# Re-scheduling the WKV scan pieces in the expert loop with two exponent buffers, and re-splitting the reloads and residual adds in the tail

A Trainium2 kernel in raw Bass, reviewed for correctness before it was run.

## The reference

~~~python
import numpy as np
import jax
import jax.numpy as jnp
def _softmax(x, axis=-1):
    return jax.nn.softmax(x, axis=axis)
def _gelu(x):
    return jax.nn.gelu(x, approximate=True)
def _silu(x):
    return jax.nn.silu(x)
def _sigmoid(x):
    return jax.nn.sigmoid(x)
def _layernorm(x, axis=-1, eps=1e-05):
    m = jnp.mean(x, axis=axis, keepdims=True)
    v = jnp.var(x, axis=axis, keepdims=True)
    return (x - m) / jnp.sqrt(v + eps)
def _scatter_add(tgt, idx, src, axis=0):
    return tgt.at[idx].add(src)
def _segment_sum(src, seg, n):
    return jax.ops.segment_sum(src, seg, n)
kernel_name = 'mk_recurrent_d1_jaxref_r8_defa77'
def setup_inputs(seed: int=0):
    np.random.seed(seed)
    _w = jnp.asarray
    def _L0_attn_setup():
        import jax, jax.numpy as jnp
        import numpy as np
        NEG_INF = -1e+38
        def _wkv_scan(time_decay, time_first, key, value):
            B, S, D = key.shape
            w = -jnp.exp(time_decay)
            def step(carry, kv):
                num, den, mx = carry
                k, v = kv
                m_out = jnp.maximum(mx, k + time_first)
                e1 = jnp.exp(mx - m_out)
                e2 = jnp.exp(k + time_first - m_out)
                out = (e1 * num + e2 * v) / (e1 * den + e2)
                m_new = jnp.maximum(mx + w, k)
                e1 = jnp.exp(mx + w - m_new)
                e2 = jnp.exp(k - m_new)
                return ((e1 * num + e2 * v, e1 * den + e2, m_new), out)
            init = (jnp.zeros((B, D), jnp.float32), jnp.zeros((B, D), jnp.float32), jnp.full((B, D), NEG_INF, jnp.float32))
            kv = (jnp.moveaxis(key, 1, 0), jnp.moveaxis(value, 1, 0))
            _, out = jax.lax.scan(step, init, kv)
            return jnp.moveaxis(out, 0, 1)
        key = jax.random.key(seed)
        ks = jax.random.split(key, 10)
        B, S, H = (4, 256, 256)
        D = H
        return {'hidden': jax.random.normal(ks[0], (B, S, H), jnp.float32), 'time_decay': jax.random.normal(ks[1], (D,), jnp.float32), 'time_first': jax.random.normal(ks[2], (D,), jnp.float32), 'time_mix_key': jax.random.uniform(ks[3], (1, 1, H), jnp.float32), 'time_mix_value': jax.random.uniform(ks[4], (1, 1, H), jnp.float32), 'time_mix_receptance': jax.random.uniform(ks[5], (1, 1, H), jnp.float32), 'Wk': jax.random.normal(ks[6], (D, H), jnp.float32) / np.sqrt(H), 'Wv': jax.random.normal(ks[7], (D, H), jnp.float32) / np.sqrt(H), 'Wr': jax.random.normal(ks[8], (D, H), jnp.float32) / np.sqrt(H), 'Wo': jax.random.normal(ks[9], (H, D), jnp.float32) / np.sqrt(D)}
    _L0_attn_in = _L0_attn_setup()
    def _L0_ffn_setup():
        import jax, jax.numpy as jnp
        import numpy as np
        D_MODEL = 256
        FFN_HIDDEN = 256
        N_EXPERTS = 16
        TOP_K = 4
        key = jax.random.key(seed)
        k1, k2, k3, k4, k5 = jax.random.split(key, 5)
        scale = 1.0 / np.sqrt(D_MODEL)
        x = jax.random.normal(k1, (2, 512, D_MODEL), dtype=jnp.float32)
        w_router = jax.random.normal(k2, (N_EXPERTS, D_MODEL), dtype=jnp.float32) * scale
        w_gate = jax.random.normal(k3, (N_EXPERTS, D_MODEL, FFN_HIDDEN), dtype=jnp.float32) * scale
        w_up = jax.random.normal(k4, (N_EXPERTS, D_MODEL, FFN_HIDDEN), dtype=jnp.float32) * scale
        w_down = jax.random.normal(k5, (N_EXPERTS, FFN_HIDDEN, D_MODEL), dtype=jnp.float32) * (1.0 / np.sqrt(FFN_HIDDEN))
        return {'x': x, 'w_router': w_router, 'w_gate': w_gate, 'w_up': w_up, 'w_down': w_down}
    _L0_ffn_in = _L0_ffn_setup()
    _d = {'L0_attn_hidden': _L0_attn_in['hidden'], 'L0_attn_time_decay': _L0_attn_in['time_decay'], 'L0_attn_time_first': _L0_attn_in['time_first'], 'L0_attn_time_mix_key': _L0_attn_in['time_mix_key'], 'L0_attn_time_mix_value': _L0_attn_in['time_mix_value'], 'L0_attn_time_mix_receptance': _L0_attn_in['time_mix_receptance'], 'L0_attn_Wk': _L0_attn_in['Wk'], 'L0_attn_Wv': _L0_attn_in['Wv'], 'L0_attn_Wr': _L0_attn_in['Wr'], 'L0_attn_Wo': _L0_attn_in['Wo'], 'L0_ffn_w_router': _L0_ffn_in['w_router'], 'L0_ffn_w_gate': _L0_ffn_in['w_gate'], 'L0_ffn_w_up': _L0_ffn_in['w_up'], 'L0_ffn_w_down': _L0_ffn_in['w_down']}
    _x0 = _d['L0_attn_hidden']
    _d['L0_attn_hidden'] = jax.random.normal(jax.random.fold_in(jax.random.key(seed), 1), (4, 512, 256), dtype=_x0.dtype)
    del _x0
    return _d
def reference(L0_attn_hidden, L0_attn_time_decay, L0_attn_time_first, L0_attn_time_mix_key, L0_attn_time_mix_value, L0_attn_time_mix_receptance, L0_attn_Wk, L0_attn_Wv, L0_attn_Wr, L0_attn_Wo, L0_ffn_w_router, L0_ffn_w_gate, L0_ffn_w_up, L0_ffn_w_down):
    def _L0_attn_ref(hidden, time_decay, time_first, time_mix_key, time_mix_value, time_mix_receptance, Wk, Wv, Wr, Wo):
        import jax, jax.numpy as jnp
        import numpy as np
        NEG_INF = -1e+38
        def _wkv_scan(time_decay, time_first, key, value):
            B, S, D = key.shape
            w = -jnp.exp(time_decay)
            def step(carry, kv):
                num, den, mx = carry
                k, v = kv
                m_out = jnp.maximum(mx, k + time_first)
                e1 = jnp.exp(mx - m_out)
                e2 = jnp.exp(k + time_first - m_out)
                out = (e1 * num + e2 * v) / (e1 * den + e2)
                m_new = jnp.maximum(mx + w, k)
                e1 = jnp.exp(mx + w - m_new)
                e2 = jnp.exp(k - m_new)
                return ((e1 * num + e2 * v, e1 * den + e2, m_new), out)
            init = (jnp.zeros((B, D), jnp.float32), jnp.zeros((B, D), jnp.float32), jnp.full((B, D), NEG_INF, jnp.float32))
            kv = (jnp.moveaxis(key, 1, 0), jnp.moveaxis(value, 1, 0))
            _, out = jax.lax.scan(step, init, kv)
            return jnp.moveaxis(out, 0, 1)
        shifted = jnp.pad(hidden, ((0, 0), (1, 0), (0, 0)))[:, :-1]
        xk = hidden * time_mix_key + shifted * (1.0 - time_mix_key)
        xv = hidden * time_mix_value + shifted * (1.0 - time_mix_value)
        xr = hidden * time_mix_receptance + shifted * (1.0 - time_mix_receptance)
        k = jnp.einsum('bsh,dh->bsd', xk, Wk)
        v = jnp.einsum('bsh,dh->bsd', xv, Wv)
        r = jax.nn.sigmoid(jnp.einsum('bsh,dh->bsd', xr, Wr))
        rwkv = _wkv_scan(time_decay, time_first, k, v)
        return jnp.einsum('bsd,hd->bsh', r * rwkv, Wo)
    def _L0_ffn_ref(x, w_router, w_gate, w_up, w_down):
        import jax, jax.numpy as jnp
        import numpy as np
        D_MODEL = 256
        FFN_HIDDEN = 256
        N_EXPERTS = 16
        TOP_K = 4
        B, S, D = x.shape
        xt = x.reshape(-1, D)
        logits = jnp.einsum('td,ed->te', xt, w_router)
        probs = jax.nn.softmax(logits, axis=-1)
        top_w, top_e = jax.lax.top_k(probs, TOP_K)
        top_w = top_w / jnp.sum(jnp.abs(top_w), axis=-1, keepdims=True)
        out = jnp.zeros_like(xt)
        for e in range(N_EXPERTS):
            coeff = jnp.sum(jnp.where(top_e == e, top_w, 0.0), axis=-1)
            h = jax.nn.silu(xt @ w_gate[e]) * (xt @ w_up[e])
            out = out + coeff[:, None] * (h @ w_down[e])
        return out.reshape(B, S, D)
    x = L0_attn_hidden
    xn = _layernorm(x, axis=-1)
    s = _L0_attn_ref(xn, L0_attn_time_decay, L0_attn_time_first, L0_attn_time_mix_key, L0_attn_time_mix_value, L0_attn_time_mix_receptance, L0_attn_Wk, L0_attn_Wv, L0_attn_Wr, L0_attn_Wo)
    g = _silu(_L0_ffn_ref(xn, L0_ffn_w_router, L0_ffn_w_gate, L0_ffn_w_up, L0_ffn_w_down))
    x = x + s * g
    return x
_drawn_inputs = setup_inputs
def setup_inputs(seed=0):
    import zlib
    import numpy as np
    out = dict(_drawn_inputs(seed))
    spreads = {}
    factors = {'L0_attn_time_decay': 3.284,
     'L0_attn_time_first': 3.693,
     'L0_attn_time_mix_key': 5.44,
     'L0_attn_time_mix_value': 3.047,
     'L0_attn_time_mix_receptance': 6.339,
     'L0_attn_Wk': 3.254,
     'L0_attn_Wr': 3.259}
    for name, (base, spread) in spreads.items():
        noise = np.random.default_rng([zlib.crc32(name.encode()), seed]).standard_normal(out[name].shape)
        drawn = base * np.exp(spread * noise) if base else spread * noise
        out[name] = jnp.asarray(drawn.astype(out[name].dtype))
    for name, factor in factors.items():
        out[name] = (out[name] * factor).astype(out[name].dtype)
    return out
~~~

## The kernel before

This version passed the check below.

Parts that the change does not touch are left out, as marked.

~~~python
import concourse.bass as bass
from concourse import mybir
from contextlib import ExitStack
BATCH, SEQ, D = 4, 512, 256
E, TOPK = 16, 4
P = 128
C = D // P
TOK = BATCH * SEQ
T = TOK // P
TB = SEQ // P
ROWS = TOK * TOPK
UNIT = 2 * P
NEED = ROWS // UNIT
FIRST = NEED
PAIRS = E // 2
BLOCKS = -(-(E - 2) // 2)
NP = FIRST + 2 * BLOCKS
NT = 2 * NP
HALF = NEED // (BATCH * C)
KEY = 1 << 14
EXPS_AT = [1, 5, 9, 13, 16, 20, 24, 28]
WKV_SHORT = [13, 28]
WKV_PARTS = ((((0,), (1, 2)), ((), (3,)), ((4,), (5, 6)), ((7,), (8, 9))),
             (((0,), (1, 2)), ((), (3, 4)), ((5, 6), (7, 8, 9))))
LN_EPS = 1e-5
NEG_INF = -1e38
assert NEED % 2 == 0 and HALF == 4 and C == 2
def rwkv_times_moe(nc, x_in, vec_in, wkT_in, wvT_in, wrT_in, woT_in, wrouT_in, wgu_in, wd_in, out):
    f32, i32 = mybir.dt.float32, mybir.dt.int32
    f16 = mybir.dt.float16
    ALU = mybir.AluOpType
    ACT = mybir.ActivationFunctionType
    X = mybir.AxisListType.X
    xn_rows = nc.dram_tensor("xn_rows", [TOK, D], f32, kind="Internal").ap()
    y_rows = nc.dram_tensor("y_rows", [ROWS, D], f32, kind="Internal").ap()
    x_v = x_in.rearrange("b (t p) d -> p b t d", p=P)
    out_order = lambda a: a.rearrange("b (t p) d -> p (b t) d", p=P)
    out_v = out_order(out)
    xn_v = xn_rows.rearrange("(b t p) d -> p b t d", p=P, t=TB)
    y_v = y_rows.rearrange("(s t p) d -> p t s d", p=P, t=T)
    ctx = ExitStack()
    with ctx:
        def sb(name, shape, dt=f32):
            return ctx.enter_context(nc.sbuf_tensor(name, shape, dt))
        def sem(name):
            return ctx.enter_context(nc.semaphore(name))
        wdn = sb("wdn", [P, C, E, D])
        rows = sb("rows", [P, TOPK * T * D])
        y4 = rows[:, :].rearrange("p (s t n) -> p t s n", t=T, s=TOPK)
        wgu = rows[:, (TOPK - 1) * T * D:].rearrange("p (b c n) -> p b c n", b=4, c=C)
        kT = sb("kT", [P, C, TOK])
        vT = sb("vT", [P, C, TOK])
# ... lines 53 to 63 left out
        XG = 4
        LAG = 6
        XNT = C * BATCH * (SEQ + 1)
        MIXN = C * SEQ
        arena = sb("arena", [P, XNT + 6 * MIXN + 3 * C * D])
        at = [0]
        def carve(n):
            at[0] += n
            return arena[:, at[0] - n:at[0]]
        xnT = carve(XNT).rearrange("p (c b s) -> p c b s", c=C, b=BATCH)
        mix = [[carve(MIXN).rearrange("p (c s) -> p c s", c=C) for _ in range(3)] for _ in range(2)]
        wT = [carve(C * D).rearrange("p (c n) -> p c n", c=C) for _ in range(3)]
        at[0] = 0
        xg_own = carve(2 * 2 * D).rearrange("p (b j n) -> p b j n", b=2, j=2)
        xTg = carve(2 * C * UNIT).rearrange("p (b c t) -> p b c t", b=2, c=C)
        sg = carve(2 * C * UNIT).rearrange("p (b n) -> p b n", b=2)
        xg_mid = carve(2 * 2 * D).rearrange("p (b j n) -> p b j n", b=2, j=2)
        hT = carve(2 * C * UNIT).rearrange("p (b h t) -> p b h t", b=2, h=C)
        ysb = carve(2 * 2 * D).rearrange("p (b j n) -> p b j n", b=2, j=2)
        wkv_at = at[0]
        mrun = carve(SEQ + 1)
        num = carve(SEQ + 1)
        den = carve(SEQ + 1)
        args = carve(4 * SEQ).rearrange("p (a s) -> p a s", a=4)
        ta = carve(SEQ)
        tb = carve(SEQ)
        assert at[0] - wkv_at >= T * D
        acc = arena[:, wkv_at:wkv_at + T * D].rearrange("p (t n) -> p t n", t=T)
        xg = [xg_own[:, 0], xg_own[:, 1], xg_mid[:, 0], xg_mid[:, 1]]
        assert len(xg) == XG
        wrou = sb("wrou", [P, C, E])
        x_sb = rT[:, :, :].rearrange("p c (t n) -> p (c t) n", n=D)
        LATE = 7 * D - P // 2
        late = sb("late", [P, LATE])
        lgT = vT[0:E, 1, :].rearrange("e (b s) -> e b s", b=BATCH)
        scr_of, scr_at, scr_end = [rows[:, 0:T * D]], [0], [T * D]
        def scratch(*shape):
            n = 1
# ... lines 102 to 105 left out
            assert scr_at[0] <= scr_end[0]
            if len(shape) == 1:
                return v
            names = "abc"[:len(shape)]
            return v.rearrange(f"p ({' '.join(names)}) -> p {' '.join(names)}", **dict(zip(names, shape)))
        stats = scratch(T, 6)
# ... lines 112 to 134 left out
        ptile, prow = scratch(T * TOPK // 2).bitcast(f16), scratch(T, TOPK)
        val = scratch(2, T)
        iota_row = scratch(P)
        iota16 = scratch(P // 2).bitcast(f16)
        iota_rows16 = scratch(NT // 2).bitcast(f16)
        unmix = scratch(3 * C)
        srow = scratch(TOPK)
        padv = scratch(1)
        padt = scratch(NT)
        e_idx = scratch(2 * LAG).bitcast(i32)
        endi, endp = scratch(TOPK)[0:1].bitcast(i32), scratch(2, TOPK - 1)[0:1].bitcast(i32)
        behind, endf = scratch(TOPK - 1), scratch(TOPK)[0:1]
        dve_slots = lambda t: 2 + t % 2
        RING = 4
        ohA = sb("ohA", [P, RING, TOPK, NT], f16)
        ohB = sb("ohB", [P, RING, TOPK, P], f16)
        late_prod, eqs = (mix[0][w].rearrange("p c (u n) -> p (c u) n", n=TOPK * E) for w in range(2))
        wsel, coef = (mix[0][2][:, 0, n * T * E:(n + 1) * T * E].rearrange("p (t n) -> p t n", t=T) for n in range(2))
        flat_ohA = ohA[:, :, :, :].rearrange("p r s n -> p (r s n)").bitcast(f32)
        signed, token, odd, high = (flat_ohA[:, n * NT:(n + 1) * NT] for n in range(4))
        xre = [kT[:, n % C, (n // C) * SEQ:(n // C + 1) * SEQ].rearrange("p (t n) -> p t n", n=D) for n in range(T // 2)]
        ps = ctx.enter_context(nc.psum_tensor("ps", [P, 8, 512], f32))
        B_XT, B_G, B_HT, B_Y, B_R = 0, 1, 5, 6, 7
        XT_BANK, Y_BANK = [B_XT, B_HT], [B_Y, B_R]
        LAST_Y_BANK = [(Y_BANK[FIRST % 2], B_XT), (Y_BANK[(FIRST - 1) % 2], B_HT)]
        XN_BANK = [(B_XT, B_Y), (B_HT, B_G + 3)]
        S_BANK = [B_G, B_G + 1, B_G + 2, B_G + 3, B_XT, B_HT, B_R, B_Y]
        ADDED, SUMMED, QUARTERS = range(4), range(4, T // 2), 4
        logits = ps[:, B_R, 0:T * E].rearrange("p (t e) -> p t e", t=T)
        LG_BANK = [B_G, B_G + 1, B_G, B_G + 2]
        prefix = ps[:, B_Y, 0:(T + 1) * E].rearrange("p (t e) -> p t e", t=T + 1)
        totals = prefix[:, T, :]
        table = [ps[:, B_HT, 0:NT], ps[:, B_XT, 0:NT]]
        x_in_s = [sem(f"x_in{b}") for b in range(BATCH)]
        route_in, proj_in, wo_in = sem("route_in"), sem("proj_in"), sem("wo_in")
        wgu_loaded, wdn_in = [sem(f"wgu_loaded{i}") for i in range(4)], sem("wdn_in")
        xn_stored = sem("xn_stored")
        consts = sem("consts")
        N_CONSTS = 15
        var_ready, rstd_ready, nbias_ready = sem("var_ready"), sem("rstd_ready"), sem("nbias_ready")
        lg_psum, lg_ready, lg_copied = sem("lg_psum"), sem("lg_ready"), sem("lg_copied")
        unmix_ready, shift_ready = sem("unmix_ready"), sem("shift_ready")
        xn_ready = [sem(f"xn_ready{b}") for b in range(BATCH)]
        xnt_psum, xnt_ready = sem("xnt_psum"), sem("xnt_ready")
        zcol = sem("zcol")
# ... lines 180 to 188 left out
        index_ready, dst_ready = sem("index_ready"), sem("dst_ready")
        pool_turn, ei_ready = sem("pool_turn"), sem("ei_ready")
        xg_in = [sem(f"xg_in{i}") for i in range(XG)]
        y_out = [sem(f"y_out{i}") for i in range(2)]
        xt_psum, xt_ready = sem("xt_psum"), sem("xt_ready")
        ht_psum, ht_ready = sem("ht_psum"), sem("ht_ready")
        gate_psum, up_psum, sg_ready, h_ready = sem("gate_psum"), sem("up_psum"), sem("sg_ready"), sem("h_ready")
        y_psum, y_ready = sem("y_psum"), sem("y_ready")
        last_y_psum, last_y_ready = sem("last_y_psum"), sem("last_y_ready")
        args_ready, exps_ready = sem("args_ready"), sem("exps_ready")
        wkv_ready = sem("wkv_ready")
        dve_step, pool_step = sem("dve_step"), sem("pool_step")
        y_in = [sem(f"y_in{i}") for i in range(TOPK - 2)]
        y_third_in = [sem(f"y_third_in{i}") for i in range(QUARTERS)]
        y_last_in = [sem(f"y_last_in{i}") for i in range(T // 2)]
        xre_in = sem("xre_in")
        acc_ready, silu_ready, s_psum, ffn_times_s, res_ready = (
            sem("acc_ready"), sem("silu_ready"), sem("s_psum"), sem("ffn_times_s"), sem("res_ready"))
        out_stored, out_added, x_in_out = sem("out_stored"), sem("out_added"), sem("x_in_out")
        def wait(eng, s, value):
            if not isinstance(value, int) or value > 0:
                eng.wait_ge(s, value)
        def units_used(eng):
            return (eng.value_load(used[0:1, 0:1], min_val=NEED // 2, max_val=NP // 2),
                    eng.value_load(used[0:1, 1:2], min_val=FIRST - LAG, max_val=NP - LAG))
# ... lines 214 to 221 left out
        def downs(i):
            if i <= PAIRS + 1:
                return [i - 3] if i > 2 else []
            return [i - 3, i - 2] if i == PAIRS + 2 else [i - 2]
        by_tile = lambda a: a.rearrange("p (j n) -> p j n", j=2)
        block = ctx.enter_context(nc.Block())
        @block.sync
        def _(sp):
            for b in range(BATCH):
                sp.dma_start(x_sb[:, b * TB:(b + 1) * TB, :], x_v[:, b]).then_inc(x_in_s[b], 16)
            sp.dma_start(woT[:, :, :], woT_in.rearrange("(c p) n -> p c n", p=P)).then_inc(wo_in, 16)
            for b in range(BATCH):
                sp.wait_ge(xn_ready[b], TB)
                sp.dma_start(xn_v[:, b], x_sb[:, b * TB:(b + 1) * TB, :]).then_inc(xn_stored, 16)
            sp.dma_start(wdn[:, :, :, :].rearrange("p c e n -> p (c e n)"), wd_in).then_inc(wdn_in, 16)
            sp.wait_ge(slots_known, 3)
            def reload(b):
                sp.wait_ge(wkv_ready, C * (b + 1))
                for n in range(C * b, C * (b + 1)):
                    sp.dma_start(xre[n], out_order(x_in)[:, 2 * n:2 * n + 2, :]).then_inc(xre_in, 16)
            reload(0)
            halves = lambda a: a.rearrange("b s d -> (b s) d")[0:len(ADDED) * 2 * P]
            sp.dma_start(halves(out), halves(x_in)).then_inc(x_in_out, 16)
            reload(1)
            reload(2)
            counts = [sp.value_load(slot_done[0:1, n:n + 1], min_val=1, max_val=32 * (NP // 2 + 1))
                      for n in range(2 * (TOPK - 1))]
            scattered = [sp.value_load(used[0:1, 3 + par:4 + par], min_val=32 * (NEED // 2), max_val=32 * (NP // 2 + 1))
                         for par in range(2)]
            for s in range(TOPK - 1):
                if s == TOPK - 2:
                    reload(BATCH - 1)
                for par in range(2):
                    sp.wait_ge(y_out[par], counts[2 * s + par])
                if s < TOPK - 2:
                    sp.dma_start(y4[:, :, s, :], y_v[:, :, s, :]).then_inc(y_in[s], 16)
                else:
                    for q in range(QUARTERS):
                        tt = slice(q * TB, (q + 1) * TB)
                        sp.dma_start(y4[:, tt, s, :], y_v[:, tt, s, :]).then_inc(y_third_in[q], 16)
            sp.wait_ge(last_y_psum, 2 * 2)
            for par in range(2):
                sp.wait_ge(y_out[par], scattered[par])
            for n in range(T // 2):
                sp.dma_start(y4[:, 2 * n:2 * n + 2, TOPK - 1, :], y_v[:, 2 * n:2 * n + 2, TOPK - 1, :]).then_inc(y_last_in[n], 16)
            for n in SUMMED:
                sp.wait_ge(res_ready, n - SUMMED[0] + 1)
                sp.dma_start(out_v[:, 2 * n:2 * n + 2, :], acc[:, 2 * n:2 * n + 2, :]).then_inc(out_stored, 16)
            sp.wait_ge(out_stored, 16 * len(SUMMED))
            sp.wait_ge(out_added, 16 * len(ADDED))
        @block.gpsimd
        def _(pool):
            done = [0]
# ... lines 275 to 297 left out
            pool.wait_ge(consts, N_CONSTS)
            for b in range(BATCH):
                t = slice(b * TB, (b + 1) * TB)
                pool.wait_ge(var_ready, b + 1)
                link(pool.tensor_scalar(veps[:, t], mv[:, t, 1], LN_EPS, None, ALU.add))
                pool.tensor_tensor(rstd[:, t], veps[:, t], mhalf, ALU.pow).then_inc(rstd_ready, 1)
            pool.wait_ge(digits_ready, 1)
            for t in range(T):
                if t >= RING:
                    pool.wait_ge(oh_used, t - RING + 1)
                for s in range(dve_slots(t), TOPK):
                    ins = pool.tensor_scalar(ohB[:, t % RING, s], iota_row, prow[:, t, s:s + 1], val[:, 1 - s % 2, t:t + 1],
                                             ALU.is_equal, ALU.mult)
                ins.then_inc(ohB_ready, 1)
            pool.wait_ge(index_ready, 1)
            pool.wait_ge(xn_stored, 16 * BATCH)
            pool.wait_ge(mix_ready, 2 * 3)
            def wait_alone(s, value):
# ... lines 316 to 337 left out
            for i in range(FIRST):
                if i == 2:
                    pool.wait_ge(mix_ready, BATCH * 3)
                step(i)
            pool.wait_ge(slots_known, 3)
            blocks, low = units_used(pool)
            optional(pool, blocks, step)
            first = pool.value_load(used[0:1, 2:3], min_val=2 * (FIRST - LAG), max_val=2 * (NP - LAG))
            pool.tensor_copy(e_idx[:, :], dst_idx[:, bass.ds(first, 2 * LAG)]).then_inc(ei_ready, 1)
            pool.wait_ge(ei_ready, 1)
            for n in range(LAG - 2):
# ... lines 349 to 361 left out
        def _(act):
# ... lines 363 to 382 left out
            def evac_xnt(b):
                for c in range(C):
                    act.wait_ge(xnt_psum, C * b + c + 1)
                    nc.scalar.copy(xnT[:, c, b, 1:SEQ + 1], ps[:, XN_BANK[b % 2][c], :]).then_inc(xnt_ready, 1)
            def shifted(b, w):
                act.wait_ge(xnt_ready, C * (b + 1))
# ... lines 389 to 397 left out
            act.wait_ge(route_in, 16 * 2)
            nc.scalar.activation(decay[:, :], vec[:, 0:C], ACT.Exp).then_inc(decay_ready, 1)
            normalise(0)
            normalise(1)
# ... lines 402 to 411 left out
            for b in range(BATCH):
                for w in range(3):
                    for c in range(C):
# ... lines 415 to 418 left out
                        if w == 2 and n < 3 * C:
                            act.wait_ge(xn_stored, 16 * BATCH)
                        if w == 2:
                            nc.scalar.activation(dst, src, ACT.Sigmoid).then_inc(proj_out, 1)
                        else:
                            nc.scalar.copy(dst, src).then_inc(proj_out, 1)
                    if b == 0 and w == 0:
                        act.wait_ge(z_ready, 1)
                        nc.scalar.activation(prob, z, ACT.Exp).then_inc(ez_ready, 1)
                    if b + 2 < BATCH:
                        shifted(b + 2, w)
                    if b == 2 and w == 2:
# ... lines 431 to 433 left out
            def next_expert(i, blocks=None):
                if i < FIRST:
                    load_expert(i)
                else:
                    with act.If(blocks > NEED // 2 + (i - FIRST) // 2):
                        load_expert(i)
# ... lines 440 to 443 left out
            def silu(i, par):
                mixed_unit = isinstance(i, int) and i < PAIRS
                act.wait_ge(up_psum if mixed_unit else gate_psum, i + 1)
                wait(act, h_ready, i - 1)
                src = ps[:, B_G + 2 * par:B_G + 2 * par + 2, 0:D] if mixed_unit else ps[:, B_G + 2 * par, :]
                dst = by_tile(sg[:, par]) if mixed_unit else sg[:, par]
                nc.scalar.activation(dst, src, ACT.Silu).then_inc(sg_ready, 1)
            def evac_h(i, par):
                act.wait_ge(ht_psum, i + 1)
                wait(act, y_psum, i - 1)
                nc.scalar.copy(hT[:, par].rearrange("p h t -> p (h t)"), ps[:, Y_BANK[par], :]).then_inc(ht_ready, 1)
            def evac_y(i, par, scattered):
                act.wait_ge(y_psum, i + 1)
                wait(act, y_out[par], scattered)
                nc.scalar.copy(ysb[:, par].rearrange("p j n -> p (j n)"), ps[:, Y_BANK[par], :]).then_inc(y_ready, 1)
            def step(i, blocks=None):
                evac_x(i)
                if i > 0:
                    if i - 1 in EXPS_AT:
                        piece = EXPS_AT.index(i - 1)
                        act.wait_ge(args_ready, piece + 1)
                        nc.scalar.activation(args, args, ACT.Exp).then_inc(exps_ready, 1)
                    silu(i - 1, (i - 1) % 2)
                    if i + 1 < NP:
                        next_expert(i + 1, blocks)
                if i - 2 in range(PAIRS):
                    evac_h(i - 2, i % 2)
                for n in downs(i):
                    evac_y(n, n % 2, 32 * (n // 2))
            for i in range(FIRST - 1):
                step(i)
            act.wait_ge(slots_known, 3)
            blocks, low = units_used(act)
            step(FIRST - 1, blocks)
            optional(act, blocks, lambda i: step(i, blocks))
            silu(low + LAG - 1, (FIRST - 1) % 2)
            for n, (par, column) in enumerate(((FIRST % 2, 5), ((FIRST - 1) % 2, 5))):
# ... lines 481 to 484 left out
            for n in range(T // 2):
                act.wait_ge(acc_ready, n + 1)
                tt = slice(2 * n, 2 * n + 2)
                nc.scalar.activation(acc[:, tt, :], acc[:, tt, :], ACT.Silu).then_inc(silu_ready, 1)
        @block.tensor
        def _(pe):
# ... lines 491 to 503 left out
            def route(b):
                pe.wait_ge(xnt_ready, C * (b + 1))
                if b == 2:
                    pe.wait_ge(lg_ready, 1)
                product(ps[0:E, LG_BANK[b], :], lambda c: wrou[:, c, :], lambda c: xnT[:, c, b, 1:SEQ + 1]).then_inc(lg_psum, 1)
            def logits_back(b):
                pe.wait_ge(lg_ready, b + 1)
# ... lines 511 to 528 left out
            pe.wait_ge(proj_in, 16 * 3)
            def project(b, between=lambda n: None):
                for w in range(3):
                    pe.wait_ge(mix_ready, b * 3 + w + 1)
                    for c in range(C):
                        n = (b * 3 + w) * C + c
                        wait(pe, proj_out, n - 3)
                        product(ps[:, B_G + n % 4, :], lambda h: wT[w][:, h, c * P:(c + 1) * P],
                                lambda h: mix[b % 2][w][:, h, :]).then_inc(proj_psum, 1)
                        between(w * C + c)
            def count_rows(b):
# ... lines 540 to 585 left out
            def gate_up_mixed(i, par):
                pe.wait_ge(xt_ready, i + 1)
                wait(pe, h_ready, i - 1)
                for j, done in ((0, gate_psum), (1, up_psum)):
                    buffer = (2 * i + j) % 4
                    pe.wait_ge(wgu_loaded[buffer], 16 * (i // 2 + 1))
                    product(ps[:, B_G + 2 * par + j, :], lambda c: xTg[:, par, c, j * P:(j + 1) * P],
                            lambda c: wgu[:, buffer, c, :]).then_inc(done, 1)
            def transpose_h(i, par):
                pe.wait_ge(h_ready, i + 1)
# ... lines 596 to 605 left out
            def gate_up(i, par, loads):
# ... lines 607 to 610 left out
                for half, free, done in ((0, sg_ready, gate_psum), (1, h_ready, up_psum)):
                    wait(pe, free, i - 1)
                    for h in range(C):
                        at_n = half * D + h * P
                        ins = product(ps[:, B_G + 2 * par + half, h * UNIT:(h + 1) * UNIT],
                                      lambda c: wgu[:, par, c, at_n:at_n + P],
                                      lambda c: xTg[:, par, c, :])
                    ins.then_inc(done, 1)
            def down_tile(bank, j, par, expert):
                return product(ps[:, bank, j * D:(j + 1) * D], lambda h: hT[:, par, h, j * P:(j + 1) * P],
                               lambda h: wdn[:, h, bass.ds(expert, 1), :].rearrange("p a n -> p (a n)"))
            def down(i, par, expert):
                pe.wait_ge(h_ready, i + 1)
                wait(pe, y_ready, i - 1)
                down_tile(Y_BANK[par], 0, par, expert)
                down_tile(Y_BANK[par], 1, par, expert).then_inc(y_psum, 1)
            def down_last(n, i, par, expert):
                pe.wait_ge(h_ready, i + 1)
                wait(pe, y_ready, i - 1)
                for j in range(2):
                    down_tile(LAST_Y_BANK[n][j], j, par, expert).then_inc(last_y_psum, 1)
            def expert_of(i):
                return pe.value_load(tile_expert[0:1, bass.ds(i, 1)], min_val=0, max_val=E - 1)
            def step(i):
                transpose_x(i)
                if 0 < i <= PAIRS:
                    gate_up_mixed(i - 1, (i - 1) % 2)
                elif i > PAIRS:
                    gate_up(i - 1, (i - 1) % 2, 16 * ((i - 1) // 2 + 1))
                if i - 2 in range(PAIRS):
                    transpose_h(i - 2, i % 2)
                if i == 3:
                    pe.wait_ge(wdn_in, 16)
                for n in downs(i):
                    if n < PAIRS:
                        down_mixed(n, n % 2)
                    else:
                        down(n, n % 2, expert_of(2 * n))
            pe.wait_ge(experts_ready, 1)
            for i in range(FIRST):
                if i == 1:
                    pe.wait_ge(proj_out, BATCH * 3 * C)
                step(i)
            blocks, low = units_used(pe)
            optional(pe, blocks, step)
            gate_up(low + LAG - 1, (FIRST - 1) % 2, 16 * blocks)
            first = pe.value_load(used[0:1, 2:3], min_val=2 * (FIRST - LAG), max_val=2 * (NP - LAG))
            down_last(0, low + LAG - 2, FIRST % 2, expert_of(first + 2 * (LAG - 2)))
            down_last(1, low + LAG - 1, (FIRST - 1) % 2, expert_of(first + 2 * (LAG - 1)))
            pe.wait_ge(wo_in, 16)
            pe.wait_ge(wkv_ready, C * BATCH)
            for n in range(T // 2):
                for m in range(2):
                    if S_BANK[n] in LAST_Y_BANK[m]:
                        pe.wait_ge(last_y_ready, 2 * m + LAST_Y_BANK[m].index(S_BANK[n]) + 1)
                for j in range(2):
                    t = 2 * n + j
                    ins = product(ps[:, S_BANK[n], j * D:(j + 1) * D], lambda c: rT[:, c, t * P:(t + 1) * P],
                                  lambda c: woT[:, c, :])
                ins.then_inc(s_psum, 1)
        @block.vector
        def _(dve):
            V = nc.vector
# ... lines 674 to 682 left out
            V.tensor_scalar(unmix, vec[:, 2 * C:5 * C], -1.0, 1.0, ALU.mult, ALU.add).then_inc(unmix_ready, 1)
            for b in range(BATCH + 1):
                if b < BATCH:
                    dve.wait_ge(x_in_s[b], 16)
                    for t in range(b * TB, (b + 1) * TB):
# ... lines 688 to 716 left out
            def choose(b):
                tt = slice(b * TB, (b + 1) * TB)
                dve.wait_ge(logits_ready, b + 1)
                V.tensor_copy(lg[:, tt], logits[:, tt]).then_inc(lg_copied, 1)
                dve.wait_ge(lg_copied, b + 1)
                for t in range(b * TB, (b + 1) * TB):
# ... lines 723 to 730 left out
                link(V.scalar_tensor_tensor(out=eq[:, tt], in0=pre[:, tt], scalar=float(TOPK), in1=eq[:, tt],
                                            op0=ALU.is_le, op1=ALU.mult))
                V.tensor_tensor(sel[:, tt], gt[:, tt], eq[:, tt], ALU.add).then_inc(sel_ready, 1)
            dve.wait_ge(consts, N_CONSTS)
            dve.wait_ge(decay_ready, 1)
# ... lines 736 to 746 left out
            choose(3)
            dve.wait_ge(sel_ready, BATCH)
            V.tensor_tensor(z, lg, inner(m8[:, :, 0]), ALU.subtract).then_inc(z_ready, 1)
            dve.wait_ge(count_ready, 1)
            link(V.tensor_scalar(ntilei, totals, float(P - 1), None, ALU.add))
# ... lines 752 to 777 left out
            V.tensor_copy(prow, prowi)
            V.tensor_tensor(ptile.rearrange("p (t s) -> p t s", t=T), posi, prowi, ALU.subtract).then_inc(digits_ready, 1)
            eq4 = eqs.rearrange("p t (s e) -> p t s e", s=TOPK)
            by_slot = lambda a: a.unsqueeze(2).to_broadcast([P, T, TOPK, E])
            def row_weights():
                dve.wait_ge(ez_ready, 1)
                dve.wait_ge(proj_psum, (BATCH - 1) * 3 * C)
                V.tensor_reduce(rsum, prob, X, ALU.add)
                link(V.tensor_tensor_scan(flat(slot), flat(keep), flat(sel), 0.0, ALU.mult, ALU.add))
# ... lines 787 to 825 left out
            MIX_AT = {0: (1, 0), 2: (1, 1), 4: (1, 2), 6: (2, 0), 8: (2, 1), 9: (2, 2), 11: (3, 0), 13: (3, 1)}
            for t in range(T):
# ... lines 828 to 833 left out
                if t % 2 == 0:
# ... lines 835 to 837 left out
                    V.tensor_tensor(ohA[:, r:r + 2].rearrange("p r s n -> p (r s) n"),
                                    iota_rows16.unsqueeze(1).to_broadcast([P, 2 * TOPK, NT]),
                                    ptile[:, t * TOPK:(t + 2) * TOPK].unsqueeze(2).to_broadcast([P, 2 * TOPK, NT]),
                                    ALU.is_equal)
                for s in range(dve_slots(t)):
                    ins = V.tensor_scalar(ohB[:, t % RING, s], iota16, prow[:, t, s:s + 1], val[:, 1 - s % 2, t:t + 1],
                                          ALU.is_equal, ALU.mult)
# ... lines 845 to 848 left out
            link(V.tensor_tensor(signed[:, :], signed[:, :], table[1], ALU.add))
            link(V.scalar_tensor_tensor(out=token[:, :], in0=signed[:, :], scalar=-1.0, in1=signed[:, :], op0=ALU.mult, op1=ALU.max))
            link(V.tensor_scalar(dst_idx[:, :], token[:, :], -1.0, None, ALU.add))
            V.tensor_scalar(tok_idx[:, :], dst_idx[:, :], TOK - 1, None, ALU.bitwise_and).then_inc(index_ready, 1)
# ... lines 853 to 864 left out
            def hidden(i, par):
                dve.wait_ge(sg_ready, i + 1)
                dve.wait_ge(up_psum, i + 1)
                wait(dve, y_psum, i - 1)
                V.tensor_tensor(hT[:, par].rearrange("p h t -> p (h t)"), sg[:, par], ps[:, B_G + 2 * par + 1, :],
                                ALU.mult).then_inc(h_ready, 1)
            def wkv(o, c, part):
                piece = o * C + c
                cols = slice(o * SEQ, (o + 1) * SEQ)
                k, v, r = kT[:, c, cols], vT[:, c, cols], rT[:, c, cols]
                w, first = decay[:, c:c + 1], vec[:, C + c:C + c + 1]
                m_old, m_new = mrun[:, 0:SEQ], mrun[:, 1:SEQ + 1]
                e_keep, e_new, o_keep, o_new = (args[:, a, :] for a in range(4))
                H = SEQ // 2
                if part == 0:
                    V.memset(mrun[:, 0:1], NEG_INF)
                    V.memset(num[:, 0:1], 0.0)
                    V.memset(den[:, 0:1], 0.0)
                    link(V.tensor_tensor_scan(m_new, w.to_broadcast([P, SEQ]), k, NEG_INF, ALU.add, ALU.max))
                elif part == 1:
                    V.scalar_tensor_tensor(out=e_keep, in0=m_old, scalar=w, in1=m_new, op0=ALU.add, op1=ALU.subtract)
                    V.tensor_tensor(e_new, k, m_new, ALU.subtract)
                    link(V.scalar_tensor_tensor(out=ta, in0=k, scalar=first, in1=m_old, op0=ALU.add, op1=ALU.max))
                elif part == 2:
                    V.tensor_tensor(o_keep, m_old, ta, ALU.subtract)
                    V.scalar_tensor_tensor(out=o_new, in0=k, scalar=first, in1=ta, op0=ALU.add,
                                           op1=ALU.subtract).then_inc(args_ready, 1)
                elif part == 3:
                    dve.wait_ge(exps_ready, piece + 1)
                    link(V.tensor_tensor(tb, e_new, v, ALU.mult))
                    link(V.tensor_tensor_scan(num[:, 1:SEQ + 1], e_keep, tb, 0.0, ALU.mult, ALU.add))
                elif part == 4:
                    V.tensor_tensor_scan(den[:, 1:SEQ + 1], e_keep, e_new, 0.0, ALU.mult, ALU.add)
                    V.tensor_tensor(ta, o_new, v, ALU.mult)
                    link(V.tensor_tensor(tb, o_keep, num[:, 0:SEQ], ALU.mult))
                elif part == 5:
                    V.tensor_tensor(ta, ta, tb, ALU.add)
                    link(V.tensor_tensor(o_keep, o_keep, den[:, 0:SEQ], ALU.mult))
                elif part == 6:
                    link(V.tensor_tensor(o_keep, o_keep, o_new, ALU.add))
                elif part == 7:
                    V.reciprocal(o_keep[:, 0:H], o_keep[:, 0:H])
                elif part == 8:
                    link(V.reciprocal(o_keep[:, H:SEQ], o_keep[:, H:SEQ]))
                elif part == 9:
                    link(V.tensor_tensor(ta, ta, o_keep, ALU.mult))
                    V.tensor_tensor(r, ta, r, ALU.mult).then_inc(wkv_ready, 1)
                    dve.wait_ge(wkv_ready, piece + 1)
            def step(i):
                piece = max(n for n in range(BATCH * C) if EXPS_AT[n] <= i + 1)
                u = i - EXPS_AT[piece] + 1
                parts = WKV_PARTS[EXPS_AT[piece] in WKV_SHORT][u]
                for part in parts[0]:
                    wkv(piece // C, piece % C, part)
                if i < PAIRS:
                    hidden_mixed(i, i % 2)
                else:
                    hidden(i, i % 2)
                for part in parts[1]:
                    wkv(piece // C, piece % C, part)
            def weighted(n, k):
                for t in (2 * n, 2 * n + 1):
                    if k == 0:
                        ins = V.tensor_scalar(acc[:, t, :], y4[:, t, 0, :], coef4[:, t, 0:1], None, ALU.mult)
                    else:
                        ins = V.scalar_tensor_tensor(out=acc[:, t, :], in0=y4[:, t, k, :], scalar=coef4[:, t, k:k + 1],
                                                     in1=acc[:, t, :], op0=ALU.mult, op1=ALU.add)
                return ins
            def summed(k, groups):
                for n in groups:
                    ins = weighted(n, k)
                link(ins)
            for i in range(FIRST - 2):
                step(i)
            blocks, low = units_used(dve)
            optional(dve, blocks, lambda i: hidden(i - 2, i % 2))
            groups = range(T // 2)
            dve.wait_ge(y_in[0], 16)
            summed(0, groups)
            hidden(low + LAG - 2, FIRST % 2)
            dve.wait_ge(y_in[1], 16)
            summed(1, groups[:6])
            hidden(low + LAG - 1, (FIRST - 1) % 2)
            summed(1, groups[6:])
            for q in range(QUARTERS):
                dve.wait_ge(y_third_in[q], 16)
                summed(2, groups[2 * q:2 * q + 2])
            def gated(n):
                tt = slice(2 * n, 2 * n + 2)
                dve.wait_ge(silu_ready, n + 1)
                dve.wait_ge(s_psum, n + 1)
                V.tensor_tensor(acc[:, tt, :], acc[:, tt, :], ps[:, S_BANK[n], :].rearrange("p (t n) -> p t n", t=2),
                                ALU.mult).then_inc(ffn_times_s, 1)
            def residual(n):
                tt = slice(2 * n, 2 * n + 2)
                dve.wait_ge(ffn_times_s, n + 1)
                V.tensor_tensor(acc[:, tt, :], acc[:, tt, :], xre[n], ALU.add).then_inc(res_ready, 1)
            dve.wait_ge(xre_in, 16 * (T // 2))
            for n in groups:
                dve.wait_ge(y_last_in[n], 16)
                weighted(n, TOPK - 1).then_inc(acc_ready, 1)
                if n > 0:
                    gated(n - 1)
                if n - 2 in SUMMED:
                    residual(n - 2)
            residual(T // 2 - 2)
            gated(T // 2 - 1)
            residual(T // 2 - 1)
def kernel(**inputs):
    import numpy as np
# ... lines 975 to 979 left out
    arrays = {
        "x_in": a["attn_hidden"],
        "vec_in": vecs.reshape(5, C, P).transpose(2, 0, 1).reshape(P, 5 * C),
        "wkT_in": a["attn_Wk"].T, "wvT_in": a["attn_Wv"].T, "wrT_in": a["attn_Wr"].T, "woT_in": a["attn_Wo"].T,
# ... lines 984 to 990 left out
    args = [nc.dram_tensor(k, v.shape, mybir.dt.from_np(v.dtype), kind="ExternalInput").ap() for k, v in arrays.items()]
    out = nc.dram_tensor("out", arrays["x_in"].shape, mybir.dt.float32, kind="ExternalOutput").ap()
    rwkv_times_moe(nc, *args, out)
    r = run_bass_kernel_spmd(nc, [arrays], core_ids=[0])
    return r.results[0]["out"]
~~~

## The change

The change overlaps neighbouring WKV pieces. The exponents of piece p+1 are prepared in a second `args` buffer, held in the idle third slot of `rows`, while piece p is still being finished, and an explicit table `WKV_AT` says which parts follow each unit's `hidden`. The running-max temporary gets its own buffer `tm`, so preparation no longer clobbers `ta`. In the tail, six of the eight output blocks take their residual by accumulating DMA, the second-slot reload is split in two, and only two `xre` blocks are loaded. Some one-hot work moves from Pool to the Vector engine, and the first gate/up product is issued ahead of the second transpose.

~~~diff
--- before.py
+++ after.py
@@ -17,12 +17,16 @@
 NP = FIRST + 2 * BLOCKS
 NT = 2 * NP
 HALF = NEED // (BATCH * C)
 KEY = 1 << 14
-EXPS_AT = [1, 5, 9, 13, 16, 20, 24, 28]
-WKV_SHORT = [13, 28]
-WKV_PARTS = ((((0,), (1, 2)), ((), (3,)), ((4,), (5, 6)), ((7,), (8, 9))),
-             (((0,), (1, 2)), ((), (3, 4)), ((5, 6), (7, 8, 9))))
+EXPS_AT = [2, 4, 8, 11, 15, 19, 22, 26]
+WKV_AT = [((0, 0), (0, 1)), ((0, 2), (1, 0)), ((1, 1), (1, 2), (0, 3)), ((0, 4), (0, 5)), ((0, 6), (0, 7), (0, 8)),
+          ((0, 9), (2, 0), (2, 1)), ((2, 2), (1, 3)), ((1, 4), (1, 5), (1, 6)), ((1, 7), (1, 8), (1, 9)),
+          ((3, 0), (3, 1), (3, 2)), ((2, 3), (2, 4)), ((2, 5), (2, 6), (2, 7)), ((2, 8), (2, 9), (4, 0)),
+          ((4, 1), (4, 2), (3, 3)), ((3, 4), (3, 5)), ((3, 6), (3, 7), (3, 8)), ((3, 9), (5, 0), (5, 1)),
+          ((5, 2), (4, 3)), ((4, 4), (4, 5), (4, 6)), ((4, 7), (4, 8), (4, 9)), ((6, 0), (6, 1), (6, 2)),
+          ((5, 3), (5, 4)), ((5, 5), (5, 6), (5, 7)), ((5, 8), (5, 9), (7, 0)), ((7, 1), (7, 2)), ((6, 3), (6, 4)),
+          ((6, 5), (6, 6), (6, 7), (6, 8)), ((6, 9), (7, 3)), ((7, 4), (7, 5), (7, 6)), ((7, 7), (7, 8), (7, 9))]
 LN_EPS = 1e-5
 NEG_INF = -1e38
 assert NEED % 2 == 0 and HALF == 4 and C == 2
 def rwkv_times_moe(nc, x_in, vec_in, wkT_in, wvT_in, wrT_in, woT_in, wrouT_in, wgu_in, wd_in, out):
@@ -83,9 +87,11 @@
         wkv_at = at[0]
         mrun = carve(SEQ + 1)
         num = carve(SEQ + 1)
         den = carve(SEQ + 1)
-        args = carve(4 * SEQ).rearrange("p (a s) -> p a s", a=4)
+        exponents = [carve(4 * SEQ), rows[:, (TOPK - 2) * T * D:(TOPK - 2) * T * D + 4 * SEQ]]
+        args = [a.rearrange("p (a s) -> p a s", a=4) for a in exponents]
+        tm = carve(SEQ)
         ta = carve(SEQ)
         tb = carve(SEQ)
         assert at[0] - wkv_at >= T * D
         acc = arena[:, wkv_at:wkv_at + T * D].rearrange("p (t n) -> p t n", t=T)
@@ -143,9 +149,9 @@
         padt = scratch(NT)
         e_idx = scratch(2 * LAG).bitcast(i32)
         endi, endp = scratch(TOPK)[0:1].bitcast(i32), scratch(2, TOPK - 1)[0:1].bitcast(i32)
         behind, endf = scratch(TOPK - 1), scratch(TOPK)[0:1]
-        dve_slots = lambda t: 2 + t % 2
+        dve_slots = lambda t: 3 if t % 4 else 2
         RING = 4
         ohA = sb("ohA", [P, RING, TOPK, NT], f16)
         ohB = sb("ohB", [P, RING, TOPK, P], f16)
         late_prod, eqs = (mix[0][w].rearrange("p c (u n) -> p (c u) n", n=TOPK * E) for w in range(2))
@@ -158,9 +164,9 @@
         XT_BANK, Y_BANK = [B_XT, B_HT], [B_Y, B_R]
         LAST_Y_BANK = [(Y_BANK[FIRST % 2], B_XT), (Y_BANK[(FIRST - 1) % 2], B_HT)]
         XN_BANK = [(B_XT, B_Y), (B_HT, B_G + 3)]
         S_BANK = [B_G, B_G + 1, B_G + 2, B_G + 3, B_XT, B_HT, B_R, B_Y]
-        ADDED, SUMMED, QUARTERS = range(4), range(4, T // 2), 4
+        ADDED, SUMMED, QUARTERS = range(6), range(6, T // 2), 4
         logits = ps[:, B_R, 0:T * E].rearrange("p (t e) -> p t e", t=T)
         LG_BANK = [B_G, B_G + 1, B_G, B_G + 2]
         prefix = ps[:, B_Y, 0:(T + 1) * E].rearrange("p (t e) -> p t e", t=T + 1)
         totals = prefix[:, T, :]
@@ -197,9 +203,9 @@
         last_y_psum, last_y_ready = sem("last_y_psum"), sem("last_y_ready")
         args_ready, exps_ready = sem("args_ready"), sem("exps_ready")
         wkv_ready = sem("wkv_ready")
         dve_step, pool_step = sem("dve_step"), sem("pool_step")
-        y_in = [sem(f"y_in{i}") for i in range(TOPK - 2)]
+        y_first_in, y_second_in = sem("y_first_in"), [sem(f"y_second_in{i}") for i in range(2)]
         y_third_in = [sem(f"y_third_in{i}") for i in range(QUARTERS)]
         y_last_in = [sem(f"y_last_in{i}") for i in range(T // 2)]
         xre_in = sem("xre_in")
         acc_ready, silu_ready, s_psum, ffn_times_s, res_ready = (
@@ -234,32 +240,31 @@
                 sp.wait_ge(xn_ready[b], TB)
                 sp.dma_start(xn_v[:, b], x_sb[:, b * TB:(b + 1) * TB, :]).then_inc(xn_stored, 16)
             sp.dma_start(wdn[:, :, :, :].rearrange("p c e n -> p (c e n)"), wd_in).then_inc(wdn_in, 16)
             sp.wait_ge(slots_known, 3)
-            def reload(b):
-                sp.wait_ge(wkv_ready, C * (b + 1))
-                for n in range(C * b, C * (b + 1)):
-                    sp.dma_start(xre[n], out_order(x_in)[:, 2 * n:2 * n + 2, :]).then_inc(xre_in, 16)
-            reload(0)
+            sp.wait_ge(wkv_ready, C)
             halves = lambda a: a.rearrange("b s d -> (b s) d")[0:len(ADDED) * 2 * P]
             sp.dma_start(halves(out), halves(x_in)).then_inc(x_in_out, 16)
-            reload(1)
-            reload(2)
             counts = [sp.value_load(slot_done[0:1, n:n + 1], min_val=1, max_val=32 * (NP // 2 + 1))
                       for n in range(2 * (TOPK - 1))]
             scattered = [sp.value_load(used[0:1, 3 + par:4 + par], min_val=32 * (NEED // 2), max_val=32 * (NP // 2 + 1))
                          for par in range(2)]
             for s in range(TOPK - 1):
-                if s == TOPK - 2:
-                    reload(BATCH - 1)
                 for par in range(2):
                     sp.wait_ge(y_out[par], counts[2 * s + par])
-                if s < TOPK - 2:
-                    sp.dma_start(y4[:, :, s, :], y_v[:, :, s, :]).then_inc(y_in[s], 16)
+                if s == 0:
+                    sp.dma_start(y4[:, :, s, :], y_v[:, :, s, :]).then_inc(y_first_in, 16)
+                elif s == 1:
+                    for q in range(2):
+                        tt = slice(q * T // 2, (q + 1) * T // 2)
+                        sp.dma_start(y4[:, tt, s, :], y_v[:, tt, s, :]).then_inc(y_second_in[q], 16)
                 else:
+                    sp.wait_ge(wkv_ready, C * BATCH)
                     for q in range(QUARTERS):
                         tt = slice(q * TB, (q + 1) * TB)
                         sp.dma_start(y4[:, tt, s, :], y_v[:, tt, s, :]).then_inc(y_third_in[q], 16)
+            for n in SUMMED:
+                sp.dma_start(xre[n], out_order(x_in)[:, 2 * n:2 * n + 2, :]).then_inc(xre_in, 16)
             sp.wait_ge(last_y_psum, 2 * 2)
             for par in range(2):
                 sp.wait_ge(y_out[par], scattered[par])
             for n in range(T // 2):
@@ -461,9 +466,9 @@
                 if i > 0:
                     if i - 1 in EXPS_AT:
                         piece = EXPS_AT.index(i - 1)
                         act.wait_ge(args_ready, piece + 1)
-                        nc.scalar.activation(args, args, ACT.Exp).then_inc(exps_ready, 1)
+                        nc.scalar.activation(args[piece % 2], args[piece % 2], ACT.Exp).then_inc(exps_ready, 1)
                     silu(i - 1, (i - 1) % 2)
                     if i + 1 < NP:
                         next_expert(i + 1, blocks)
                 if i - 2 in range(PAIRS):
@@ -631,15 +636,18 @@
                     down_tile(LAST_Y_BANK[n][j], j, par, expert).then_inc(last_y_psum, 1)
             def expert_of(i):
                 return pe.value_load(tile_expert[0:1, bass.ds(i, 1)], min_val=0, max_val=E - 1)
             def step(i):
-                transpose_x(i)
+                if i != 1:
+                    transpose_x(i)
                 if 0 < i <= PAIRS:
                     gate_up_mixed(i - 1, (i - 1) % 2)
                 elif i > PAIRS:
                     gate_up(i - 1, (i - 1) % 2, 16 * ((i - 1) // 2 + 1))
                 if i - 2 in range(PAIRS):
                     transpose_h(i - 2, i % 2)
+                if i == 1:
+                    transpose_x(i)
                 if i == 3:
                     pe.wait_ge(wdn_in, 16)
                 for n in downs(i):
                     if n < PAIRS:
@@ -873,9 +881,9 @@
                 cols = slice(o * SEQ, (o + 1) * SEQ)
                 k, v, r = kT[:, c, cols], vT[:, c, cols], rT[:, c, cols]
                 w, first = decay[:, c:c + 1], vec[:, C + c:C + c + 1]
                 m_old, m_new = mrun[:, 0:SEQ], mrun[:, 1:SEQ + 1]
-                e_keep, e_new, o_keep, o_new = (args[:, a, :] for a in range(4))
+                e_keep, e_new, o_keep, o_new = (args[piece % 2][:, a, :] for a in range(4))
                 H = SEQ // 2
                 if part == 0:
                     V.memset(mrun[:, 0:1], NEG_INF)
                     V.memset(num[:, 0:1], 0.0)
@@ -883,12 +891,12 @@
                     link(V.tensor_tensor_scan(m_new, w.to_broadcast([P, SEQ]), k, NEG_INF, ALU.add, ALU.max))
                 elif part == 1:
                     V.scalar_tensor_tensor(out=e_keep, in0=m_old, scalar=w, in1=m_new, op0=ALU.add, op1=ALU.subtract)
                     V.tensor_tensor(e_new, k, m_new, ALU.subtract)
-                    link(V.scalar_tensor_tensor(out=ta, in0=k, scalar=first, in1=m_old, op0=ALU.add, op1=ALU.max))
+                    link(V.scalar_tensor_tensor(out=tm, in0=k, scalar=first, in1=m_old, op0=ALU.add, op1=ALU.max))
                 elif part == 2:
-                    V.tensor_tensor(o_keep, m_old, ta, ALU.subtract)
-                    V.scalar_tensor_tensor(out=o_new, in0=k, scalar=first, in1=ta, op0=ALU.add,
+                    V.tensor_tensor(o_keep, m_old, tm, ALU.subtract)
+                    V.scalar_tensor_tensor(out=o_new, in0=k, scalar=first, in1=tm, op0=ALU.add,
                                            op1=ALU.subtract).then_inc(args_ready, 1)
                 elif part == 3:
                     dve.wait_ge(exps_ready, piece + 1)
                     link(V.tensor_tensor(tb, e_new, v, ALU.mult))
@@ -910,18 +918,13 @@
                     link(V.tensor_tensor(ta, ta, o_keep, ALU.mult))
                     V.tensor_tensor(r, ta, r, ALU.mult).then_inc(wkv_ready, 1)
                     dve.wait_ge(wkv_ready, piece + 1)
             def step(i):
-                piece = max(n for n in range(BATCH * C) if EXPS_AT[n] <= i + 1)
-                u = i - EXPS_AT[piece] + 1
-                parts = WKV_PARTS[EXPS_AT[piece] in WKV_SHORT][u]
-                for part in parts[0]:
-                    wkv(piece // C, piece % C, part)
                 if i < PAIRS:
                     hidden_mixed(i, i % 2)
                 else:
                     hidden(i, i % 2)
-                for part in parts[1]:
+                for piece, part in WKV_AT[i]:
                     wkv(piece // C, piece % C, part)
             def weighted(n, k):
                 for t in (2 * n, 2 * n + 1):
                     if k == 0:
@@ -938,15 +941,16 @@
                 step(i)
             blocks, low = units_used(dve)
             optional(dve, blocks, lambda i: hidden(i - 2, i % 2))
             groups = range(T // 2)
-            dve.wait_ge(y_in[0], 16)
+            dve.wait_ge(y_first_in, 16)
             summed(0, groups)
             hidden(low + LAG - 2, FIRST % 2)
-            dve.wait_ge(y_in[1], 16)
-            summed(1, groups[:6])
+            dve.wait_ge(y_second_in[0], 16)
+            summed(1, groups[:4])
             hidden(low + LAG - 1, (FIRST - 1) % 2)
-            summed(1, groups[6:])
+            dve.wait_ge(y_second_in[1], 16)
+            summed(1, groups[4:])
             for q in range(QUARTERS):
                 dve.wait_ge(y_third_in[q], 16)
                 summed(2, groups[2 * q:2 * q + 2])
             def gated(n):
@@ -957,10 +961,10 @@
                                 ALU.mult).then_inc(ffn_times_s, 1)
             def residual(n):
                 tt = slice(2 * n, 2 * n + 2)
                 dve.wait_ge(ffn_times_s, n + 1)
+                dve.wait_ge(xre_in, 16 * len(SUMMED))
                 V.tensor_tensor(acc[:, tt, :], acc[:, tt, :], xre[n], ALU.add).then_inc(res_ready, 1)
-            dve.wait_ge(xre_in, 16 * (T // 2))
             for n in groups:
                 dve.wait_ge(y_last_in[n], 16)
                 weighted(n, TOPK - 1).then_inc(acc_ready, 1)
                 if n > 0:
~~~

## The check

The check is the build for the chip, then a run in the instruction-level simulator with its race detector on. The run must end, and the outputs must be finite and agree with the reference within bounds. The ways it can end:

A. it passes
B. a data race: two accesses to the same memory (SBUF, PSUM or DRAM) that nothing orders, a PSUM bank conflict among them
C. a semaphore race: a wait that different increments can meet, or an increment or clear that is not ordered with a wait and can change what the wait sees
D. deadlock or hang: instructions wait on each other for ever, whether the build finds the cycle, the simulator stops, or the run times out
E. NaN or inf turns up in an output or on the way
F. wrong values: finite, but they differ from the reference by more than the check allows
G. a read of memory that was never written or still holds another tile's data, or an access out of bounds
H. the build refuses the kernel: no space, an operand or instruction that the hardware rules do not allow, or a check of the builder such as low-precision accumulation
I. the chip stops the program with an error

## The review, before the run

**Schedule table.** `WKV_AT` has 30 entries, which matches `range(FIRST - 2)`. Every piece has parts 0 to 9 in order. Part 2 falls at steps 1, 2, 6, 9, 13, 17, 20, 24 and part 3 at steps 2, 6, 10, 13, 17, 21, 25, 27.

**Exp handshake.** ACT issues exp p just before `silu(EXPS_AT[p])`, at 2, 4, 8, 11, 15, 19, 22, 26. Part 2 always falls at a step strictly below that value and part 3 at or above it. The Vector engine therefore never waits for an exp that itself waits for a later Vector step. `args_ready`, `exps_ready` and `wkv_ready` all rise in piece order.

**Exponent buffers.** Piece p+2 first writes `args[p % 2]` in part 1.
- (2,1) at step 5 follows (0,9), and (3,1) at step 9 follows (1,9).
- (4,1) at step 13 follows (2,9) at 12, and (5,1) at step 16 follows (3,9).
- (6,1) at step 20 follows (4,9) at 19, and (7,1) at step 24 follows (5,9) at 23.

Each part 9 ends in `dve.wait_ge(wkv_ready, piece + 1)`. ACT's exp on the buffer was already awaited in part 3.

**Shared temporaries.** Parts 3 to 9 of different pieces never overlap, so `num`, `den`, `ta` and `tb` have one owner at a time. The column-0 memsets of `num` and `den` in part 0 rewrite the same zeros and are linked before the next use. `tm` is sufficient: part 1 of a later piece does not overwrite a live `ta`.

**Least trusted place.** Step 1 runs `(0, 2), (1, 0)`. The instruction `V.tensor_tensor(o_keep, m_old, tm, ...)` reads `mrun`. Two instructions later `V.memset(mrun[:, 0:1], NEG_INF)` writes it, and then the scan does, with no `link` between. This is the only unlinked reuse of `mrun`. It is write-after-read on one in-order engine. The Trainium skill's VectorE page reports measured staleness for same-engine read-after-write, which this code links everywhere. A later write behind an earlier read on the same engine should be safe. A detector that demands completion for every conflict would report it.

**Space.** The wkv area starts at 6144 and ends at 11267, within the arena's 11784. `acc` covers 6144 to 10240, and the assert sees 5123 ≥ 4096. `tb` lies over `wT`, but its first write comes after `hidden_mixed(2)`, well after the projections.

**Second buffer in `rows`.** It occupies columns 8192 to 10240: past the visible scratch (0 to 4096), below `wgu` (12288), inside y slot 2. SP waits for `wkv_ready` at `C * BATCH` before loading that slot. An unseen user of these columns is a small risk.

**Earlier slot-0 reload.** SP no longer waits for six pieces before loading slot 0 over scratch, only for two plus the `y_out` counts. `slot_done` is read before that load. Anything in that scratch last used before the old load now has to be ordered before the new one.

**PE order.** In step 1 `gate_up_mixed(0)` needs `xt_ready` ≥ 1 and expert buffers 0 and 1. ACT steps fetch only from `next_expert(2)` on, so experts 0 and 1 must be loaded before. It needs nothing that follows `evac_x(1)`, so there is no cycle. The `proj_out` wait still precedes it, and the banks (1 and 2 against 5) are distinct.

**Tail counts.**
- `SUMMED` is {6, 7}. In the loop `n - 2` reaches only 5, and the trailing calls do residuals 6 and 7.
- `res_ready` reaches 2, `out_stored` 32 and `xre_in` 32, all matching their waits.
- `xre[6]` and `xre[7]` are the batch-3 parts of `kT`, loaded after `wkv_ready` reaches 8.
- The pre-copy covers rows 0 to 1535, exactly blocks 0 to 5. The accumulating loop on Pool is not shown and must iterate over `ADDED`.
- Second-slot halves are tiles 0–7 and 8–15, matching `groups[:4]` and `groups[4:]`.

**One-hot split.** `dve_slots` gives 2 or 3, so Pool always has at least one slot, `ins` is defined, and the slots still partition.

**Numerics.** The arithmetic is unchanged.

Chances: A 0.74, B 0.14, C 0.01, D 0.04, E 0.01, F 0.03, G 0.01, H 0.02, I 0.00.
Forecast: A

## The result

The version failed with a data race.

~~~text
RaceCondition: Single-core race (core 0)
WRITE(arena) without proper synchronization with prior op READ(arena) which is DVE instruction #269, but this WRITE is only synchronized with DVE instructions through #267.
Prior Instruction I-5392 : DVE TensorTensor out=[dt.float32@arena_set+8707:[[11784, 128], [1, 512]]] in=[dt.float32@arena_set+6144:[[11784, 128], [1, 512]], dt.float32@arena_set+9731:[[11784, 128], [1, 512]]] op=AluOpType.subtract 
Current Instruction I-5394 : DVE Memset out=[dt.float32@arena_set+6144:[[11784, 128], [1, 1]]] mode=Const constant=4271273625 
~~~

## The repair

A later version passed the same check. Against the failing version:

~~~diff
--- before.py
+++ after.py
@@ -879,21 +879,24 @@
             def wkv(o, c, part):
                 piece = o * C + c
                 cols = slice(o * SEQ, (o + 1) * SEQ)
                 k, v, r = kT[:, c, cols], vT[:, c, cols], rT[:, c, cols]
                 w, first = decay[:, c:c + 1], vec[:, C + c:C + c + 1]
                 m_old, m_new = mrun[:, 0:SEQ], mrun[:, 1:SEQ + 1]
                 e_keep, e_new, o_keep, o_new = (args[piece % 2][:, a, :] for a in range(4))
                 H = SEQ // 2
                 if part == 0:
-                    V.memset(mrun[:, 0:1], NEG_INF)
-                    V.memset(num[:, 0:1], 0.0)
-                    V.memset(den[:, 0:1], 0.0)
+                    if piece == 0:
+                        V.memset(mrun[:, 0:1], NEG_INF)
+                        V.memset(num[:, 0:1], 0.0)
+                        link(V.memset(den[:, 0:1], 0.0))
+                    else:
+                        dve.wait_ge(args_ready, piece)
                     link(V.tensor_tensor_scan(m_new, w.to_broadcast([P, SEQ]), k, NEG_INF, ALU.add, ALU.max))
                 elif part == 1:
                     V.scalar_tensor_tensor(out=e_keep, in0=m_old, scalar=w, in1=m_new, op0=ALU.add, op1=ALU.subtract)
                     V.tensor_tensor(e_new, k, m_new, ALU.subtract)
                     link(V.scalar_tensor_tensor(out=tm, in0=k, scalar=first, in1=m_old, op0=ALU.add, op1=ALU.max))
                 elif part == 2:
                     V.tensor_tensor(o_keep, m_old, tm, ALU.subtract)
                     V.scalar_tensor_tensor(out=o_new, in0=k, scalar=first, in1=tm, op0=ALU.add,
                                            op1=ALU.subtract).then_inc(args_ready, 1)
~~~

## Why

**The operands identify the pair.** Counting `carve` calls from `wkv_at` = 6144:
- `mrun` starts at 6144, `num` at 6657 and `den` at 7170.
- The first exponent buffer starts at 7683, `tm` at 9731 and `ta` at 10243.
- `o_keep` of an even piece is row 2 of that buffer: 7683 + 2·512 = 8707.

The prior instruction writes 8707 and reads 6144 and 9731 with `subtract`. That is `V.tensor_tensor(o_keep, m_old, tm, ALU.subtract)`, part 2 of an even piece. The current instruction writes one column at 6144. Its constant 4271273625 is the bit pattern of -1e38, so it is `V.memset(mrun[:, 0:1], NEG_INF)`, the first line of part 0.

**Only one place puts these side by side.** The second entry of `WKV_AT` is `((0, 2), (1, 0))`, so part 0 of piece 1 directly follows part 2 of piece 0. I-5392 and I-5394 leave one instruction between them, which fits the `o_new` instruction. That instruction carries `.then_inc(args_ready, 1)`, but nothing shown of the failing version makes the Vector engine wait on that semaphore, and part 2 has no `link`. So the memset overwrites `mrun` behind a read whose completion nothing has confirmed. The detector reports this as ordered only through #267, while the reader is #269.

In every other entry, linked instructions or the wait ending a part 9 stand between part 2 of one piece and part 0 of the next.

**Why the change exposed it.** In the previous kernel, part 0 of piece p+1 always came after part 9 of piece p, which ends in `dve.wait_ge(wkv_ready, piece + 1)`. The change gave the exponents a second buffer and the maximum its own `tm`. `mrun` stayed single while its next writer moved ahead of that wait.

**The repair.** The deciding line is `dve.wait_ge(args_ready, piece)`. For piece 1 it waits for `args_ready` ≥ 1, which is the increment on the `o_new` instruction of piece 0. That instruction is issued after the read of `m_old`, so both have finished before piece 1 writes `mrun`. In the table, part 2 of piece p−1 always precedes part 0 of piece p, so the wait cannot block for ever.

This is a real ordering edge, not a way round the detector.

Running the memsets only for piece 0 is sound, because the scans write `mrun`, `num` and `den` from column 1 on, so column 0 keeps its value. By itself it would not have been enough. The scan writes `mrun[:, 1:SEQ + 1]`, which overlaps the same read in 511 columns, and it had no ordering either. Keeping the memsets after the new wait should also clear this report (not run).

The `link` on the `den` memset acts only in piece 0 and does not touch the reported pair.

**Not settled.** The bodies of `link` and `hidden_mixed` are left out. It is therefore not counted which instruction is #267; the linked `tm` instruction of part (0, 1) is the likely one.

## On a chip

Nothing shown proves harm on a chip. The Trainium skill's VectorE page measures stale data for a same-engine read after a write with no semaphore and reports no measurement for a later instruction's write after a read, and here a whole 512-column instruction appears to stand between the two. The reported memset would only store the -1e38 already in that column; the scan behind it, equally unordered, is the write that could change values if the order ever failed.

## The review in hindsight

The review found the exact pair. It quoted both instructions, placed them in step 1, noted "with no `link` between", and correctly called it "the only unlinked reuse of `mrun`". It then chose another letter, giving B 0.14 and forecasting A.

The step that went wrong is "A later write behind an earlier read on the same engine should be safe." That answers a question about the chip, while the check runs a race detector. The next sentence of the review named what such a detector might do, and the matter was left open.

The code held a hint, though not a proof. Part 9 ends with the Vector engine waiting for its own increment, `dve.wait_ge(wkv_ready, piece + 1)`. Apart from `r`, which no later piece uses, its last instruction touches only `ta`, and the next piece to use `ta` writes it before reading it. In the kernel that passed, that wait therefore ordered a write after a read on one engine, although between two pieces the `link` on the scan in the next part 0 stood before that write as well. The review itself relied on this wait for the exponent buffers, so the missing counterpart for `mrun` should have weighed more.

The other suspicions it closed held: the later version, changed only in part 0, passed.

## What to carry to other kernels

When a software pipeline is deepened by duplicating some buffers, list every buffer the early stage writes and find, for each one left single, the wait between its last reader and its new writer. In hand-synchronised code under this race detector, look for a completion wait before a write after a read on the same engine too: program order did not satisfy the check here. If the last reader's group already increments a semaphore for another engine, a wait on that semaphore before the rewrite may supply the missing edge, as `args_ready` did here; check that no read of the buffer follows the increment and that no earlier increment can meet the awaited value.
